# Adaptive-norm transformer block with causal ALiBi attention and FP4-rounded gated FFN

A Trainium2 kernel in Tile, and a series of changes to it. Each change is traced through the code, then its result is given.

The kernel first loads the weights, rounds the feed-forward weights to FP4 blocks with `fp4`, transposes them on the tensor engine, and computes the modulation table `mod`. For each batch it runs causal attention in four head groups: one pass of matmuls takes the row maxima, a second takes the exponentials, the next group's maxima are interleaved through `m_steps`, and the value matmuls and the division are put off through the list `later`. The feed-forward part then normalizes, rounds and transposes 512 rows at a time, and the next batch's `attention_input` is issued in the middle of it. Three PSUM pools of 3, 4 and 1 buffers supply the matmul and transpose outputs, while the SBUF pools `const` and `sb` hold everything else. No semaphore is written by hand: data dependencies and tag slots order the engines, and a slot passes on only after every access to its tile.

## The inputs

The reference program's inputs, by name, type and shape:

~~~text
L0_attn_x: float32 [16, 1024, 256]
L0_attn_q_w: float32 [256, 256]
L0_attn_q_b: float32 [256]
L0_attn_k_w: float32 [256, 256]
L0_attn_k_b: float32 [256]
L0_attn_v_w: float32 [256, 256]
L0_attn_v_b: float32 [256]
L0_attn_o_w: float32 [256, 256]
L0_attn_o_b: float32 [256]
L0_ffn_w_gate: float32 [704, 256]
L0_ffn_w_up: float32 [704, 256]
L0_ffn_w_down: float32 [256, 704]
L0_c: float32 [16, 256]
L0_wmod: float32 [256, 1536]
~~~

## The kernel

This version passes the check below.

~~~python
import math
from contextlib import ExitStack
import concourse.bass as bass
import concourse.tile as tile
from concourse import mybir
from concourse._compat import with_exitstack
from concourse.masks import make_identity
F32 = mybir.dt.float32
I32 = mybir.dt.int32
BF16 = mybir.dt.bfloat16
AF = mybir.ActivationFunctionType
ALU = mybir.AluOpType
AX = mybir.AxisListType
PSUM = bass.MemoryType.PSUM
P = 128
D = 256
H = 16
HD = 16
NG = 4
FF = 704
FH = FF // 2
BLK = 16
EPS = 1e-5
MASKED = -1e30
R_FEAT = 4
R_MAX = R_FEAT + HD
MAGIC = 1.5 * 2.0**22
TIES_DOWN = 1.0 - 2.0**-21
EXPONENT = 0x7F800000
@with_exitstack
def adaln_block(ctx: ExitStack, tc: tile.TileContext, a: dict, out: bass.AP):
    nc = tc.nc
    x_in = a["x"]
    B, S, _ = x_in.shape
    NT = S // P
    NQ = S // 512
    KF = (FF + P - 1) // P
    k_rows = [min(P, FF - k * P) for k in range(KF)]
    const = ctx.enter_context(tc.tile_pool(name="const", bufs=1))
    sb = ctx.enter_context(tc.tile_pool(name="sb", bufs=2))
    ps_s = ctx.enter_context(tc.tile_pool(name="ps_s", bufs=3, space=PSUM))
    ps_g = ctx.enter_context(tc.tile_pool(name="ps_g", bufs=4, space=PSUM))
    ps_v = ctx.enter_context(tc.tile_pool(name="ps_v", bufs=1, space=PSUM))
    def bank(pool=ps_g):
        return pool.tile([P, 512], F32, tag="bank", name="bank")
    def load_x(b):
        t = sb.tile([P, NT, D], F32, tag="x", name="x")
        nc.sync.dma_start(t, x_in[b].rearrange("(t p) d -> p t d", p=P))
        return t
    x_next = load_x(0)
    ident = const.tile([P, P], F32, tag="ident", name="ident")
    make_identity(nc, ident)
    ident16 = const.tile([P, P], BF16, tag="ident16", name="ident16")
    nc.vector.tensor_copy(ident16, ident)
    mask_qk = const.tile([P, P], BF16, tag="mask_qk", name="mask_qk")
    mask_kq = const.tile([P, P], BF16, tag="mask_kq", name="mask_kq")
    for m, sign in ((mask_qk, 1), (mask_kq, -1)):
        mf = sb.tile([P, P], F32, tag="mf", name="mf", bufs=1)
        nc.gpsimd.memset(mf, 0.0)
        nc.gpsimd.affine_select(
            out=mf, in_=mf, compare_op=ALU.is_ge, fill=MASKED, base=0,
            pattern=[[-sign, P]], channel_multiplier=sign,
        )
        nc.vector.tensor_copy(m, mf)
    neg_magic = const.tile([P, 1], F32, tag="neg_magic", name="neg_magic")
    nc.gpsimd.memset(neg_magic, -MAGIC)
    neg_half = const.tile([P, NT], F32, tag="neg_half", name="neg_half")
    nc.gpsimd.memset(neg_half, -0.5)
    def load(name, shape, src, eng=None):
        t = const.tile(list(shape), F32, tag=name, name=name)
        (eng or nc.scalar).dma_start(t, src)
        return t
    wq = load("wq", [P, 2, NG * P], a["wq"].rearrange("(c p) m -> p c m", p=P))
    wk = load("wk", [P, 2, NG * P], a["wk"].rearrange("(c p) m -> p c m", p=P))
    wv = load("wv", [P, 2, D], a["wv"].rearrange("(c p) m -> p c m", p=P))
    wo = load("wo", [P, NG, D], a["wo"].rearrange("(g p) m -> p g m", p=P))
    vb = load("vb", [P, D], a["vb"].partition_broadcast(P))
    tab_q = load("tab_q", [P, NG, 512], a["tab_q"])
    tab_k = load("tab_k", [P, NG, 512], a["tab_k"])
    off_q = load("off_q", [P, NG, NQ], a["off_q"])
    off_k = load("off_k", [P, NG, NQ], a["off_k"])
    bq = load("bq", [P, NG], a["bq"])
    bk = load("bk", [P, NG], a["bk"])
    sel = load("sel", [P, 4], a["sel"])
    scale = 1.0 / math.sqrt(HD)
    nc.vector.tensor_scalar(wq, wq, scale, None, ALU.mult)
    for c in range(NQ):
        nc.vector.scalar_tensor_tensor(
            off_q[:, :, c], bq, scale, off_q[:, :, c], ALU.mult, ALU.add
        )
        nc.vector.tensor_tensor(off_k[:, :, c], bk, off_k[:, :, c], ALU.add)
    v_aug = const.tile([P, NT, H, 2 * HD], F32, tag="v_aug", name="v_aug")
    nc.gpsimd.memset(v_aug, 1.0)
    n_max = []
    for i in range(2):
        t = const.tile([P, NT, P], F32, tag=f"n_max{i}", name=f"n_max{i}")
        nc.gpsimd.memset(t, 0.0)
        n_max.append(t)
    def fp4(v, rows, n):
        v = v[:rows]
        v3 = v.rearrange("p (n b) -> p n b", b=BLK)
        sc = sb.tile([P, 3, 64], F32, tag="sc", name="sc")
        am, r, ns = (sc[:rows, i, :n] for i in range(3))
        nc.vector.tensor_reduce(am, v3, axis=AX.X, op=ALU.max, apply_absolute_value=True)
        nc.vector.tensor_scalar(am, am, 1.0 / 6.0, 1e-12, ALU.mult, ALU.max)
        nc.vector.reciprocal(r, am)
        nc.vector.tensor_scalar(r, r, TIES_DOWN, None, ALU.mult)
        nc.vector.tensor_scalar(ns, am, -1.0, None, ALU.mult)
        nc.vector.tensor_tensor(v3, v3, r.unsqueeze(2).to_broadcast([rows, n, BLK]), ALU.mult)
        e = sb.tile([P, 1024], I32, tag="pt", name="e")[:rows, : n * BLK]
        nc.vector.tensor_scalar(e, v.bitcast(I32), EXPONENT, None, ALU.bitwise_and)
        m = e.bitcast(F32)
        nc.scalar.activation(m, m, AF.Relu, bias=neg_magic[:rows], scale=MAGIC)
        nc.vector.scalar_tensor_tensor(v, m, MAGIC, v, ALU.add, ALU.add)
        nc.vector.scalar_tensor_tensor(v, m, MAGIC, v, ALU.add, ALU.subtract)
        nc.gpsimd.tensor_tensor(v3, v3, ns.unsqueeze(2).to_broadcast([rows, n, BLK]), ALU.mult)
    w_gu = const.tile([P, 2, 2 * FF], F32, tag="w_gu", name="w_gu")
    w_dn = const.tile([P, KF, D], F32, tag="w_dn", name="w_dn")
    for i, w in enumerate((a["w_gate"], a["w_up"])):
        for r in range(KF):
            n = k_rows[r]
            wt = sb.tile([P, D], F32, tag="wt", name="wt")
            nc.sync.dma_start(wt[:n], w[r * P : r * P + n])
            fp4(wt, n, D // BLK)
            tp = bank()
            for c in range(2):
                nc.tensor.transpose(
                    tp[:, c * P : c * P + n], wt[:n, c * P : (c + 1) * P], ident[:n, :n]
                )
            o = i * FF + r * P
            nc.scalar.copy(
                w_gu[:, :, o : o + n],
                tp[:, : 2 * P].rearrange("p (c n) -> p c n", c=2)[:, :, :n],
            )
    for r in range(2):
        wt = sb.tile([P, FF], F32, tag="h", name="wd")
        nc.sync.dma_start(wt, a["w_down"][r * P : (r + 1) * P])
        fp4(wt, P, FF // BLK)
        for k in range(KF):
            n = k_rows[k]
            tp = bank()
            nc.tensor.transpose(tp[:n, :P], wt[:, k * P : k * P + n], ident)
            nc.scalar.copy(w_dn[:n, k, r * P : (r + 1) * P], tp[:n, :P])
    wmod = sb.tile([P, 2, 6 * D], F32, tag="o_t", name="wmod", bufs=1)
    nc.sync.dma_start(wmod, a["wmod"].rearrange("(c p) m -> p c m", p=P))
    c_sb = sb.tile([B, D], F32, tag="wt", name="c_sb")
    nc.sync.dma_start(c_sb, a["c"])
    nc.scalar.activation(c_sb, c_sb, AF.Silu)
    c_t = const.tile([P, 2, B], F32, tag="c_t", name="c_t")
    for c in range(2):
        tp = bank()
        nc.tensor.transpose(tp[:, :B], c_sb[:, c * P : (c + 1) * P], ident[:B, :B])
        nc.scalar.copy(c_t[:, c, :], tp[:, :B])
    mod = const.tile([B, 6, D], F32, tag="mod", name="mod")
    mod_f = mod.rearrange("b m d -> b (m d)")
    for n in range(3):
        mp = bank()
        for c in range(2):
            nc.tensor.matmul(
                mp[:B], lhsT=c_t[:, c, :], rhs=wmod[:, c, n * 512 : (n + 1) * 512],
                start=c == 0, stop=c == 1,
            )
        nc.scalar.copy(mod_f[:, n * 512 : (n + 1) * 512], mp[:B])
    for m in (1, 4):
        nc.vector.tensor_scalar(mod[:, m, :], mod[:, m, :], 1.0, None, ALU.add)
    for m in (2, 5):
        g = mod[:, m, :]
        mag = sb.tile([B, D], F32, tag="mag", name="mag", bufs=1)
        nc.vector.scalar_tensor_tensor(mag, g, -1.0, g, ALU.mult, ALU.max)
        nc.vector.tensor_scalar(mag, mag, 0.25, None, ALU.max)
        nc.vector.tensor_scalar(g, g, 0.0, 2.0, ALU.is_ge, ALU.mult)
        nc.vector.scalar_tensor_tensor(g, g, -1.0, mag, ALU.add, ALU.mult)
    mod_t = const.tile([P, 2, 2, B], F32, tag="mod_t", name="mod_t")
    for m in range(2):
        for c in range(2):
            tp = bank()
            nc.tensor.transpose(tp[:, :B], mod[:, m, c * P : (c + 1) * P], ident[:B, :B])
            nc.scalar.copy(mod_t[:, m, c, :], tp[:, :B])
    def normalized(src, n, dst):
        mv = sb.tile([P, NT, 2], F32, tag="mv", name="mv")
        for t in range(n):
            st = sb.tile([P, 6], F32, tag="st", name="st", bufs=4)
            nc.vector.bn_stats(st, src[:, t, :])
            nc.vector.bn_aggr(mv[:, t, :], st)
        rs = sb.tile([P, NT], F32, tag="rs", name="rs")[:, :n]
        nc.vector.tensor_scalar(rs, mv[:, :n, 1], EPS, None, ALU.add)
        nc.gpsimd.tensor_tensor(rs, rs, neg_half[:, :n], ALU.pow)
        for t in range(n):
            nc.vector.tensor_scalar(
                dst[:, t, :], src[:, t, :], mv[:, t, 0:1], rs[:, t : t + 1],
                ALU.subtract, ALU.mult,
            )
    def attention_input(b, x):
        h_t = sb.tile([P, 2, S], F32, tag="h_t", name="h_t", bufs=1)
        for q in range(NQ):
            hn = sb.tile([P, 4, D], F32, tag="hn", name="hn", bufs=2)
            normalized(x[:, 4 * q : 4 * q + 4, :], 4, hn)
            for c in range(2):
                tp = bank()
                for t in range(4):
                    nc.tensor.transpose(
                        tp[:, t * P : (t + 1) * P], hn[:, t, c * P : (c + 1) * P], ident
                    )
                nc.scalar.activation(
                    h_t[:, c, q * 512 : (q + 1) * 512], tp, AF.Identity,
                    bias=mod_t[:, 0, c, b : b + 1], scale=mod_t[:, 1, c, b : b + 1],
                )
        for t in range(0, NT, 2):
            vp = bank()
            for i in range(2):
                for c in range(2):
                    nc.tensor.matmul(
                        vp[:, i * D : (i + 1) * D],
                        lhsT=h_t[:, c, (t + i) * P : (t + i + 1) * P], rhs=wv[:, c, :],
                        start=c == 0, stop=c == 1,
                    )
            for i in range(2):
                nc.vector.tensor_tensor(
                    v_aug[:, t + i, :, :HD],
                    vp[:, i * D : (i + 1) * D].rearrange("p (h d) -> p h d", d=HD),
                    vb.rearrange("p (h d) -> p h d", d=HD), ALU.add,
                )
        return h_t
    def project(g, h_t):
        q_g = sb.tile([P, S], F32, tag="q_g", name="q_g")
        k_g = sb.tile([P, S], F32, tag="k_g", name="k_g")
        for w, dst, tab, off in ((wq, q_g, tab_q, off_q), (wk, k_g, tab_k, off_k)):
            for n in range(NQ):
                pp = bank()
                for c in range(2):
                    nc.tensor.matmul(
                        pp, lhsT=w[:, c, g * P : (g + 1) * P],
                        rhs=h_t[:, c, n * 512 : (n + 1) * 512],
                        start=c == 0, stop=c == 1,
                    )
                nc.vector.scalar_tensor_tensor(
                    dst[:, n * 512 : (n + 1) * 512], pp, off[:, g, n : n + 1],
                    tab[:, g, :], ALU.add, ALU.add,
                )
        return q_g, k_g
    def maxima_steps(g, q_g, k_g):
        nm = n_max[g % 2]
        part = sb.tile([P, NT, 4, 2], F32, tag="part", name="part")
        def step(qb, kc):
            n = min(512, (qb + 1) * P - kc * 512)
            diag = (qb * P) // 512 == kc
            sc = []
            for j in range(4):
                r = slice(32 * j, 32 * j + 32)
                s = bank()
                nc.tensor.matmul(
                    s[:, :n], lhsT=q_g[r, qb * P : (qb + 1) * P],
                    rhs=k_g[r, kc * 512 : kc * 512 + n], start=True, stop=not diag,
                )
                sc.append(s)
            for j, s in enumerate(sc):
                if diag:
                    nc.tensor.matmul(
                        s[:, n - P : n], lhsT=ident16, rhs=mask_qk, start=False, stop=True
                    )
                c = 32 * j + R_MAX
                dst = nm[:, qb, c : c + 1] if qb < 4 else part[:, qb, j, kc : kc + 1]
                nc.vector.tensor_reduce(dst, s[:, :n], axis=AX.X, op=ALU.max, negate=True)
        return [
            (lambda qb=qb, kc=kc: step(qb, kc))
            for qb in range(NT)
            for kc in range(qb * P // 512 + 1)
        ], part
    def with_maxima(g, q_g, part):
        nm = n_max[g % 2]
        for j in range(4):
            c = 32 * j + R_MAX
            nc.vector.tensor_tensor(
                nm[:, 4:, c], part[:, 4:, j, 0], part[:, 4:, j, 1], ALU.min
            )
        q2 = sb.tile([P, S], F32, tag="q2", name="q2")
        for n in range(NQ):
            tp = bank()
            for i in range(4):
                nc.tensor.transpose(tp[:, i * P : (i + 1) * P], nm[:, 4 * n + i, :], ident)
            cols = slice(n * 512, (n + 1) * 512)
            nc.vector.tensor_tensor(q2[:, cols], tp, q_g[:, cols], ALU.add)
        return q2
    def softmax_steps(g, q2, k_g, o_t):
        av = {}
        def scores(qc, kb):
            q0 = max(0, kb * P - qc * 512)
            diag = kb >= 4 * qc
            pt = sb.tile([P, 4, 512], F32, tag="pt", name="pt")
            for j in range(4):
                r = slice(32 * j, 32 * j + 32)
                s = bank(ps_s)
                nc.tensor.matmul(
                    s[:, q0:], lhsT=k_g[r, kb * P : (kb + 1) * P],
                    rhs=q2[r, qc * 512 + q0 : (qc + 1) * 512], start=True, stop=not diag,
                )
                if diag:
                    nc.tensor.matmul(
                        s[:, q0 : q0 + P], lhsT=ident16, rhs=mask_kq, start=False, stop=True
                    )
                nc.scalar.activation(pt[:, j, q0:], s[:, q0:], AF.Exp)
            return pt, q0
        def values(qc, kb, pt, q0):
            if kb == 0:
                av[qc] = bank(ps_v)
            for j in range(4):
                nc.tensor.matmul(
                    av[qc][32 * j : 32 * j + 32, q0:], lhsT=v_aug[:, kb, 4 * g + j, :],
                    rhs=pt[:, j, q0:], start=kb == 0, stop=kb == 4 * qc + 3,
                )
            if kb == 4 * qc + 3:
                o_s = sb.tile([P, 512], F32, tag="o_s", name="o_s")
                nc.scalar.copy(o_s, av[qc])
                later.append(lambda: sums(qc, o_s))
        def sums(qc, o_s):
            sp = bank()
            for i in range(4):
                nc.tensor.matmul(
                    sp[:, 4 * i : 4 * i + 4], lhsT=o_s[:, i * P : (i + 1) * P], rhs=sel,
                    start=True, stop=True,
                )
            rc = sb.tile([P, 16], F32, tag="rc", name="rc")
            nc.vector.reciprocal(rc, sp[:, :16])
            rx = sb.tile([P, 16, 32], F32, tag="rx", name="rx")
            nc.gpsimd.tensor_copy(rx, rc.unsqueeze(2).to_broadcast([P, 16, 32]))
            later.append(lambda: divide(qc, o_s, rx))
        def divide(qc, o_s, rx):
            rp = bank()
            for i in range(4):
                nc.tensor.transpose(
                    rp[:, i * P : (i + 1) * P],
                    rx[:, 4 * i : 4 * i + 4, :].rearrange("p j r -> p (j r)"), ident,
                )
            nc.vector.tensor_tensor(o_t[:, g, qc * 512 : (qc + 1) * 512], o_s, rp, ALU.mult)
        def step(qc, kb):
            pt, q0 = scores(qc, kb)
            due, later[:] = later[:], []
            for f in due:
                f()
            later.append(lambda: values(qc, kb, pt, q0))
        return [
            (lambda qc=qc, kb=kb: step(qc, kb)) for qc in range(NQ) for kb in range(4 * qc + 4)
        ]
    later = []
    def attention(h_t, o_t):
        q_g, k_g = project(0, h_t)
        steps, part = maxima_steps(0, q_g, k_g)
        for f in steps:
            f()
        q2 = with_maxima(0, q_g, part)
        for g in range(NG):
            k_now = k_g
            m_steps = []
            if g + 1 < NG:
                q_g, k_g = project(g + 1, h_t)
                m_steps, part = maxima_steps(g + 1, q_g, k_g)
            s_steps = softmax_steps(g, q2, k_now, o_t)
            for i, f in enumerate(s_steps):
                f()
                if i < len(m_steps):
                    m_steps[i]()
            if g + 1 < NG:
                q2 = with_maxima(g + 1, q_g, part)
        while later:
            due, later[:] = later[:], []
            for f in due:
                f()
    def modulation(b):
        one = sb.tile([B, P], F32, tag="one", name="one")
        nc.vector.tensor_copy(one, ident[:B, b : b + 1].to_broadcast([B, P]))
        bc = sb.tile([P, 4, D], F32, tag="bc", name="bc", bufs=1)
        for n in range(2):
            mp = bank()
            nc.tensor.matmul(
                mp, lhsT=one, rhs=mod_f[:, 512 + n * 512 : 1024 + n * 512],
                start=True, stop=True,
            )
            nc.scalar.copy(
                bc[:, 2 * n : 2 * n + 2, :], mp.rearrange("p (m d) -> p m d", m=2)
            )
        return bc
    def attention_output(x, o_t, bc):
        for t in range(0, NT, 2):
            op = bank()
            for i in range(2):
                for g in range(NG):
                    nc.tensor.matmul(
                        op[:, i * D : (i + 1) * D],
                        lhsT=o_t[:, g, (t + i) * P : (t + i + 1) * P], rhs=wo[:, g, :],
                        start=g == 0, stop=g == NG - 1,
                    )
            y = sb.tile([P, 2, D], F32, tag="y", name="y")
            nc.vector.tensor_tensor(
                y, op.rearrange("p (t d) -> p t d", t=2),
                bc[:, 0:1, :].to_broadcast([P, 2, D]), ALU.mult,
            )
            nc.vector.tensor_tensor(x[:, t : t + 2, :], x[:, t : t + 2, :], y, ALU.add)
    def ffn_input(x, bc, q):
        hn = sb.tile([P, 4, D], F32, tag="hn2", name="hn2", bufs=1)
        normalized(x[:, 4 * q : 4 * q + 4, :], 4, hn)
        nc.vector.tensor_tensor(hn, hn, bc[:, 2:3, :].to_broadcast([P, 4, D]), ALU.mult)
        nc.vector.tensor_tensor(hn, hn, bc[:, 1:2, :].to_broadcast([P, 4, D]), ALU.add)
        fp4(hn.rearrange("p t d -> p (t d)"), P, 4 * D // BLK)
        return hn
    def ffn_transposed(hn):
        x_t = sb.tile([P, 2, 512], F32, tag="q2", name="x_t")
        for c in range(2):
            tp = bank()
            for t in range(4):
                nc.tensor.transpose(
                    tp[:, t * P : (t + 1) * P], hn[:, t, c * P : (c + 1) * P], ident
                )
            nc.scalar.copy(x_t[:, c, :], tp)
        return x_t
    def ffn_up(x_t, t):
        h = sb.tile([P, FF], F32, tag="h", name="h")
        for f in range(2):
            gp, up = bank(ps_s), bank()
            for dst, o in ((gp, f * FH), (up, FF + f * FH)):
                for c in range(2):
                    nc.tensor.matmul(
                        dst[:, :FH], lhsT=x_t[:, c, t * P : (t + 1) * P],
                        rhs=w_gu[:, c, o : o + FH], start=c == 0, stop=c == 1,
                    )
            cols = slice(f * FH, (f + 1) * FH)
            nc.scalar.activation(h[:, cols], gp[:, :FH], AF.Silu)
            nc.vector.tensor_tensor(h[:, cols], h[:, cols], up[:, :FH], ALU.mult)
        fp4(h, P, FF // BLK)
        return h
    def ffn_down(b, x, bc, t, h):
        h_q = sb.tile([P, KF, P], F32, tag="h_q", name="h_q")
        for k0, k1 in ((0, 4), (4, KF)):
            tp = bank()
            for k in range(k0, k1):
                n = k_rows[k]
                nc.tensor.transpose(
                    tp[:n, (k - k0) * P : (k - k0 + 1) * P], h[:, k * P : k * P + n], ident
                )
            full = [k for k in range(k0, k1) if k_rows[k] == P]
            nc.scalar.copy(
                h_q[:, k0 : k0 + len(full), :],
                tp[:, : len(full) * P].rearrange("p (k n) -> p k n", n=P),
            )
            for k in range(k0 + len(full), k1):
                n = k_rows[k]
                nc.scalar.copy(h_q[:n, k, :], tp[:n, (k - k0) * P : (k - k0 + 1) * P])
        yp = bank()
        for k in range(KF):
            n = k_rows[k]
            nc.tensor.matmul(
                yp[:, :D], lhsT=h_q[:n, k, :], rhs=w_dn[:n, k, :],
                start=k == 0, stop=k == KF - 1,
            )
        y = sb.tile([P, 2, D], F32, tag="y", name="y2")
        nc.vector.tensor_tensor(y[:, 0, :], yp[:, :D], bc[:, 3, :], ALU.mult)
        nc.vector.tensor_tensor(y[:, 1, :], y[:, 0, :], x[:, t, :], ALU.add)
        nc.sync.dma_start(out[b, t * P : (t + 1) * P, :], y[:, 1, :])
    x = x_next
    h_t = attention_input(0, x)
    for b in range(B):
        x_next = load_x(b + 1) if b + 1 < B else None
        o_t = sb.tile([P, NG, S], F32, tag="o_t", name="o_t", bufs=1)
        attention(h_t, o_t)
        bc = modulation(b)
        attention_output(x, o_t, bc)
        hn = ffn_input(x, bc, 0)
        if x_next is not None:
            h_t = attention_input(b + 1, x_next)
        pending = []
        for q in range(NQ):
            x_t = ffn_transposed(hn)
            for t in range(4):
                if t == 1 and q + 1 < NQ:
                    hn = ffn_input(x, bc, q + 1)
                pending.append((4 * q + t, ffn_up(x_t, t)))
                if len(pending) > 1:
                    ffn_down(b, x, bc, *pending.pop(0))
        for one in pending:
            ffn_down(b, x, bc, *one)
        x = x_next
def _layout(i):
    import numpy as np
    def strips(w, at):
        o = np.zeros((H, 32, *w.shape[1:]), np.float32)
        o[:, at : at + HD] = w.reshape(H, HD, *w.shape[1:])
        return o.reshape(H * 32, *w.shape[1:])
    def col(v):
        return np.ascontiguousarray(v.reshape(NG, P, -1).transpose(1, 0, 2))
    t = {k: np.asarray(v) for k, v in i.items()}
    wo = strips(np.ascontiguousarray(t["L0_attn_o_w"].T), 0)
    wo[HD] = t["L0_attn_o_b"]
    start = 2.0 ** (-8.0 / H)
    slopes = np.array([start * start**n for n in range(H)], np.float32)
    coarse = (slopes.view(np.uint32) & np.uint32(0xFFFFF000)).view(np.float32)
    fine = slopes - coarse
    nq = t["L0_attn_x"].shape[1] // 512
    pos = np.arange(512, dtype=np.float32)
    base = 512 * np.arange(nq, dtype=np.float32)
    tabs = {}
    for name, first, sign in (("k", 0, 1.0), ("q", 1, -1.0)):
        tab = np.zeros((H, 32, 512), np.float32)
        off = np.zeros((H, 32, nq), np.float32)
        for row, part in ((first, coarse), (first + 2, fine)):
            tab[:, row] = sign * part[:, None] * pos
            off[:, row] = sign * part[:, None] * base
            tab[:, row + int(sign)] = 1.0
        tab[:, R_MAX] = 1.0 if name == "k" else 0.0
        tabs["tab_" + name] = col(tab.reshape(H * 32, 512))
        tabs["off_" + name] = col(off.reshape(H * 32, nq))
    sel = np.zeros((P, 4), np.float32)
    sel[np.arange(4) * 32 + HD, np.arange(4)] = 1.0
    return {
        "x": t["L0_attn_x"],
        "wq": strips(t["L0_attn_q_w"], R_FEAT).T,
        "wk": strips(t["L0_attn_k_w"], R_FEAT).T,
        "wv": t["L0_attn_v_w"].T,
        "wo": wo,
        "vb": t["L0_attn_v_b"],
        "bq": col(strips(t["L0_attn_q_b"], R_FEAT))[:, :, 0],
        "bk": col(strips(t["L0_attn_k_b"], R_FEAT))[:, :, 0],
        "sel": sel,
        **tabs,
        "w_gate": t["L0_ffn_w_gate"],
        "w_up": t["L0_ffn_w_up"],
        "w_down": t["L0_ffn_w_down"],
        "c": t["L0_c"],
        "wmod": t["L0_wmod"],
    }
def kernel(**inputs):
    import numpy as np
    import concourse.bacc as bacc
    from concourse.bass_utils import run_bass_kernel_spmd
    nc = bacc.Bacc("TRN2", target_bir_lowering=False, num_devices=1)
    arrays, args = {}, {}
    for name, v in _layout(inputs).items():
        v = np.ascontiguousarray(v)
        arrays[f"in_{name}"] = v
        args[name] = nc.dram_tensor(
            f"in_{name}", v.shape, mybir.dt.from_np(v.dtype), kind="ExternalInput"
        ).ap()
    out = nc.dram_tensor("out_0", arrays["in_x"].shape, F32, kind="ExternalOutput").ap()
    with tile.TileContext(nc) as tc:
        adaln_block(tc, args, out)
    r = run_bass_kernel_spmd(nc, [arrays], core_ids=[0])
    return r.results[0]["out_0"]
~~~

## The check

Each version is built for the chip and then run in the instruction-level simulator with its race detector on. The run must end, and the outputs must be finite and agree with the reference within bounds. A version can fail by a data race (a PSUM bank conflict among them), a semaphore race, a deadlock, NaN or inf, wrong values, a read of memory that it has not written, or a refusal by the build. The simulator fills memory that was never written with NaN and refuses most reads of bytes that still belong to an earlier tile. Tile gives a tile its slot at its first write; tiles of one tag take their slots in the order in which the code first writes them, while other ready work may be reordered; a deadlock over slots is found when the kernel is built.

## Change 1, to the kernel above

~~~diff
--- before.py
+++ after.py
@@ -41,8 +41,8 @@
     ps_s = ctx.enter_context(tc.tile_pool(name="ps_s", bufs=3, space=PSUM))
     ps_g = ctx.enter_context(tc.tile_pool(name="ps_g", bufs=4, space=PSUM))
     ps_v = ctx.enter_context(tc.tile_pool(name="ps_v", bufs=1, space=PSUM))
-    def bank(pool=ps_g):
-        return pool.tile([P, 512], F32, tag="bank", name="bank")
+    def bank(pool=None, tag="g"):
+        return (pool or ps_g).tile([P, 512], F32, tag=tag, name="bank")
     def load_x(b):
         t = sb.tile([P, NT, D], F32, tag="x", name="x")
         nc.sync.dma_start(t, x_in[b].rearrange("(t p) d -> p t d", p=P))
@@ -193,7 +193,7 @@
     def attention_input(b, x):
         h_t = sb.tile([P, 2, S], F32, tag="h_t", name="h_t", bufs=1)
         for q in range(NQ):
-            hn = sb.tile([P, 4, D], F32, tag="hn", name="hn", bufs=2)
+            hn = sb.tile([P, 4, D], F32, tag="hn", name="hn", bufs=1)
             normalized(x[:, 4 * q : 4 * q + 4, :], 4, hn)
             for c in range(2):
                 tp = bank()
@@ -287,9 +287,10 @@
             q0 = max(0, kb * P - qc * 512)
             diag = kb >= 4 * qc
             pt = sb.tile([P, 4, 512], F32, tag="pt", name="pt")
+            sc = []
             for j in range(4):
                 r = slice(32 * j, 32 * j + 32)
-                s = bank(ps_s)
+                s = bank(ps_s, "s")
                 nc.tensor.matmul(
                     s[:, q0:], lhsT=k_g[r, kb * P : (kb + 1) * P],
                     rhs=q2[r, qc * 512 + q0 : (qc + 1) * 512], start=True, stop=not diag,
@@ -302,7 +303,7 @@
             return pt, q0
         def values(qc, kb, pt, q0):
             if kb == 0:
-                av[qc] = bank(ps_v)
+                av[qc] = bank(ps_v, "av")
             for j in range(4):
                 nc.tensor.matmul(
                     av[qc][32 * j : 32 * j + 32, q0:], lhsT=v_aug[:, kb, 4 * g + j, :],
@@ -396,7 +397,7 @@
             )
             nc.vector.tensor_tensor(x[:, t : t + 2, :], x[:, t : t + 2, :], y, ALU.add)
     def ffn_input(x, bc, q):
-        hn = sb.tile([P, 4, D], F32, tag="hn2", name="hn2", bufs=1)
+        hn = sb.tile([P, 4, D], F32, tag="hn2", name="hn2", bufs=2)
         normalized(x[:, 4 * q : 4 * q + 4, :], 4, hn)
         nc.vector.tensor_tensor(hn, hn, bc[:, 2:3, :].to_broadcast([P, 4, D]), ALU.mult)
         nc.vector.tensor_tensor(hn, hn, bc[:, 1:2, :].to_broadcast([P, 4, D]), ALU.add)
@@ -415,7 +416,7 @@
     def ffn_up(x_t, t):
         h = sb.tile([P, FF], F32, tag="h", name="h")
         for f in range(2):
-            gp, up = bank(ps_s), bank()
+            gp, up = bank(ps_s, "s"), bank()
             for dst, o in ((gp, f * FH), (up, FF + f * FH)):
                 for c in range(2):
                     nc.tensor.matmul(
@@ -463,15 +464,13 @@
         attention(h_t, o_t)
         bc = modulation(b)
         attention_output(x, o_t, bc)
-        hn = ffn_input(x, bc, 0)
+        hns = [ffn_input(x, bc, q) for q in range(NQ)]
         if x_next is not None:
             h_t = attention_input(b + 1, x_next)
         pending = []
         for q in range(NQ):
-            x_t = ffn_transposed(hn)
+            x_t = ffn_transposed(hns[q])
             for t in range(4):
-                if t == 1 and q + 1 < NQ:
-                    hn = ffn_input(x, bc, q + 1)
                 pending.append((4 * q + t, ffn_up(x_t, t)))
                 if len(pending) > 1:
                     ffn_down(b, x, bc, *pending.pop(0))
@@ -503,7 +502,7 @@
         for row, part in ((first, coarse), (first + 2, fine)):
             tab[:, row] = sign * part[:, None] * pos
             off[:, row] = sign * part[:, None] * base
-            tab[:, row + int(sign)] = 1.0
+            tab[:, row + sign.__int__()] = 1.0
         tab[:, R_MAX] = 1.0 if name == "k" else 0.0
         tabs["tab_" + name] = col(tab.reshape(H * 32, 512))
         tabs["off_" + name] = col(off.reshape(H * 32, nq))
~~~

The change gives PSUM tiles the tags "g", "s" and "av", swaps the buffer counts of `hn` and `hn2`, calls `ffn_input` for every `q` before the next `attention_input`, and adds an unused list `sc`. Two things are to be checked: whether the tags in `ps_s`, `ps_g` and `ps_v` together need at most eight banks, and whether one `hn` slot and two `hn2` slots suffice for the new order.

`ps_s`, `ps_g` and `ps_v` are created with `bufs=3`, `bufs=4` and `bufs=1`. `scores` and `ffn_up` both call `bank(ps_s, "s")`, `values` calls `bank(ps_v, "av")`, and every other call is `bank()`, tag "g" in `ps_g`. A [P, 512] F32 tile is 2 KiB, one bank. Each pool carries one tag, so 3 + 4 + 1 = 8 banks are needed.

In `attention_input` the eight transposes of one `q` are the only readers of its `hn`, and they stand before the next `normalized` writes that tag, so one slot serves. `part` has two `kc` columns, so NQ is 2 and `hns` holds two tiles, one per `hn2` slot. `ffn_transposed(hns[q])` reads both before the next batch's `ffn_input`, and `attention_input` never uses that tag.

The earlier place of the second `ffn_input` changes no value, since `ffn_down` only reads `x` and `bc`. The two tags together still take three 4,096-byte buffers. `sc` is never read, and `sign.__int__()` gives 1 and -1.

Verdict: it passes the check.

Result: the version passed the check.

## Change 2, on top of change 1

This one passes the check and is taken as given; some later changes start from it.

~~~diff
--- before.py
+++ after.py
@@ -300,6 +300,7 @@
                         s[:, q0 : q0 + P], lhsT=ident16, rhs=mask_kq, start=False, stop=True
                     )
                 nc.scalar.activation(pt[:, j, q0:], s[:, q0:], AF.Exp)
+                sc.append(s)
             return pt, q0
         def values(qc, kb, pt, q0):
             if kb == 0:
~~~

## Change 3, to the kernel above

~~~diff
--- before.py
+++ after.py
@@ -396,7 +396,7 @@
             )
             nc.vector.tensor_tensor(x[:, t : t + 2, :], x[:, t : t + 2, :], y, ALU.add)
     def ffn_input(x, bc, q):
-        hn = sb.tile([P, 4, D], F32, tag="hn2", name="hn2", bufs=1)
+        hn = sb.tile([P, 4, D], F32, tag="hn", name="hn2", bufs=2)
         normalized(x[:, 4 * q : 4 * q + 4, :], 4, hn)
         nc.vector.tensor_tensor(hn, hn, bc[:, 2:3, :].to_broadcast([P, 4, D]), ALU.mult)
         nc.vector.tensor_tensor(hn, hn, bc[:, 1:2, :].to_broadcast([P, 4, D]), ALU.add)
~~~

The change moves the tile of `ffn_input` from its own one-buffer tag "hn2" to the tag "hn", whose two buffers `attention_input` also uses. Two things are to be checked: whether both `hn` tiles of `attention_input(b + 1, x_next)` can get slots while the tile from `ffn_input(x, bc, 0)` awaits `ffn_transposed`, and whether `ffn_input(x, bc, q + 1)` gets a slot whose earlier readers have finished.

`ffn_input(x, bc, 0)` writes a tile of tag "hn" whose last readers are the transposes of `ffn_transposed(hn)`, after `attention_input(b + 1, x_next)` in the code. That tile holds one of the two slots throughout `attention_input`. The first `hn` there takes the other slot. Its only readers are the eight transposes of `q` = 0; the earlier banks of `ps_g` and the previous `h_t` are freed by instructions that need neither of these two tiles. They stand before the second `normalized`, so the same slot comes free and the second `hn` takes it. At each first write at most one other tile of the tag is still to be read.

`part` has two `kc` columns, so NQ is 2 and `ffn_input(x, bc, q + 1)` runs once a batch, at `q` = 0 and `t` = 1. By then the code has issued the eight transposes of `ffn_transposed` on the first tile and those of both `attention_input` tiles. No earlier tile has a reader left, so a slot is granted after its accesses end.

Both calls state `bufs=2`, and dropping "hn2" shrinks `sb` by 4,096 bytes.

Verdict: it passes the check.

Result: the version passed the check.

## Change 4, on top of change 2

~~~diff
--- before.py
+++ after.py
@@ -193,7 +193,7 @@
     def attention_input(b, x):
         h_t = sb.tile([P, 2, S], F32, tag="h_t", name="h_t", bufs=1)
         for q in range(NQ):
-            hn = sb.tile([P, 4, D], F32, tag="hn", name="hn", bufs=1)
+            hn = sb.tile([P, 4, D], F32, tag="hn", name="hn", bufs=2)
             normalized(x[:, 4 * q : 4 * q + 4, :], 4, hn)
             for c in range(2):
                 tp = bank()
@@ -398,7 +398,7 @@
             )
             nc.vector.tensor_tensor(x[:, t : t + 2, :], x[:, t : t + 2, :], y, ALU.add)
     def ffn_input(x, bc, q):
-        hn = sb.tile([P, 4, D], F32, tag="hn2", name="hn2", bufs=2)
+        hn = sb.tile([P, 4, D], F32, tag="hn", name="hn2", bufs=2)
         normalized(x[:, 4 * q : 4 * q + 4, :], 4, hn)
         nc.vector.tensor_tensor(hn, hn, bc[:, 2:3, :].to_broadcast([P, 4, D]), ALU.mult)
         nc.vector.tensor_tensor(hn, hn, bc[:, 1:2, :].to_broadcast([P, 4, D]), ALU.add)
~~~

The change puts the tiles of `ffn_input` under the tag "hn" and gives that tag, shared with `attention_input`, two buffers. Two things are to be checked: whether `attention_input(b + 1, x_next)` can get an `hn` slot while both tiles in `hns` await their readers, and whether `ffn_transposed(hns[0])` can get its `ps_g` bank without waiting for the banks that `attention_input` writes earlier in the code.

`hns = [ffn_input(x, bc, q) for q in range(NQ)]` runs first, and NQ is 2 because `part` keeps two `kc` columns. Both tiles now carry the tag "hn" with `bufs=2`, so they occupy both slots. Their last readers are the transposes of `ffn_transposed(hns[q])`, which the code places after `attention_input(b + 1, x_next)`. The first `hn` of that call is written by the `tensor_scalar` in `normalized`; it needs a third slot and waits for `hns[0]`.

`ffn_transposed(hns[0])` writes its `tp` through `bank()`, tag "g" of `ps_g`. Tiles of one tag are first written in code order, and the `tp` tiles of `attention_input` come earlier under "g". Their transposes read the `hn` that has no slot. So `hn` waits for `hns[0]`, `hns[0]` for the transposes in `ffn_transposed`, those for the earlier `tp`, and that `tp` for `hn`.

The circle closes in the first batch. `ffn_down` never gets to read `x`, so both `x` slots stay taken and the `load_x` of a third batch would wait too. `one`, which depends only on `ident`, runs ahead until its two slots are full.

Verdict: it deadlocks.

Result: the version deadlocked.

~~~text
DeadlockException: Deadlock detected!
Tile x_3186 (needed by I-3187, InstDMACopy from kernel.py::48) is waiting for a slot of tag 'x' (without tag= or offset=, a tile's tag is its name) of pool 'sb' (bufs=2); all of that tag's slots are held by x_573, x_70.
Tile one_10351 (needed by I-10352, InstTensorCopy from kernel.py::372) is waiting for a slot of tag 'one' (without tag= or offset=, a tile's tag is its name) of pool 'sb' (bufs=2); all of that tag's slots are held by one_5125, one_7738.
Tile hn_2642 (needed by I-2659, InstTensorScalarPtr from kernel.py::189) is waiting for a slot of tag 'hn' (without tag= or offset=, a tile's tag is its name) of pool 'sb' (bufs=2); all of that tag's slots are held by hn2_2569, hn2_2605.
If the tiles on a line above must be live at the same time, raise bufs= for their tag or give some of them another tag.
[cut]
~~~

## Change 5, to the kernel above

~~~diff
--- before.py
+++ after.py
@@ -396,7 +396,7 @@
             )
             nc.vector.tensor_tensor(x[:, t : t + 2, :], x[:, t : t + 2, :], y, ALU.add)
     def ffn_input(x, bc, q):
-        hn = sb.tile([P, 4, D], F32, tag="hn2", name="hn2", bufs=1)
+        hn = sb.tile([P, 4, D], F32, tag="hn2", name="hn2", bufs=2)
         normalized(x[:, 4 * q : 4 * q + 4, :], 4, hn)
         nc.vector.tensor_tensor(hn, hn, bc[:, 2:3, :].to_broadcast([P, 4, D]), ALU.mult)
         nc.vector.tensor_tensor(hn, hn, bc[:, 1:2, :].to_broadcast([P, 4, D]), ALU.add)
~~~

The change raises the buffer count of the tag "hn2" in `ffn_input` from one to two. Two things are to be checked: whether the pools `const` and `sb` still fit in the usable SBUF of a partition with one more [P, 4, D] F32 buffer, and whether each `hn2` tile keeps its slot until the transposes in `ffn_transposed` have read it.

`part` keeps two `kc` columns and `part[:, 4:, j, 1]` reads the second, so NT is 8 and S is 1024. Per partition, `sb` then needs 16,384 bytes each for "x", "pt" and "o_t"; 8,192 each for "h_t", "hn", "q_g", "k_g", "q2" and now "hn2"; 4,096 each for "o_s", "rx", "y" and "bc"; 6,144 for "h_q"; 5,632 for "h"; and 7,104 for the small tags. The sum is 133,568.

`const` needs at least 81,440: 16,384 for `v_aug`, 16,384 for the two tables, 11,264 for `w_gu`, 12,288 for `wq`, `wk` and `wo`, 8,192 for `n_max`, 12,288 for `w_dn` and `mod`, and 4,640 for the rest. The Trainium skill, page "SBUF — State Buffer", leaves about 208 KiB after the descriptor scratch. The two pools need at least 215,008, so `sb` cannot be placed.

Each "hn2" tile would keep its slot until the transposes of `ffn_transposed` had read it, so the slots are in order; the bytes are not.

Verdict: the build refuses it.

Result: the version was refused by the build.

~~~text
ValueError: Not enough space for pool "sb" with 130.4375 kb per partition, max_allocated=0 in MemoryType.SB. There was 128 kb per partition left
  Pool allocated at kernel.py:40
  line 543, in kernel: adaln_block(tc, args, out)
~~~

## Change 6, on top of change 2

~~~diff
--- before.py
+++ after.py
@@ -417,7 +417,7 @@
     def ffn_up(x_t, t):
         h = sb.tile([P, FF], F32, tag="h", name="h")
         for f in range(2):
-            gp, up = bank(ps_s, "s"), bank()
+            gp, up = bank(ps_s), bank()
             for dst, o in ((gp, f * FH), (up, FF + f * FH)):
                 for c in range(2):
                     nc.tensor.matmul(
~~~

The change drops the tag "s" from the `gp` allocation in `ffn_up`, so that `gp` takes the default tag "g" in the pool `ps_s`. Two things are to be checked: whether the slots of every tag in `ps_s`, `ps_g` and `ps_v` together fit in the eight PSUM banks, and whether each `gp` slot is released by its `Silu` read before a later `gp` needs it.

`ps_s` is created with `bufs=3`, and every tag of a pool has its own set of slots. `scores` calls `bank(ps_s, "s")`, while `ffn_up` now calls `bank(ps_s)`, whose default makes the tag "g". The same name in `ps_g` does not join them, because the pool is a different one. `ps_s` therefore holds three "s" slots and three "g" slots, each [P, 512] F32, which is 2 KiB or one bank: six banks.

The Trainium skill, page "PSUM — Partial Sum Buffer", gives eight banks per partition. Six for `ps_s` leave two. `ps_g`, created next, has its own "g" with `bufs=4` and needs four banks, 8 KiB. It does not fit, and `ps_v` would ask for one more: 6 + 4 + 1 = 11.

The second place is sound. Each `gp` is read by `nc.scalar.activation(h[:, cols], gp[:, :FH], AF.Silu)` in its own trip of `f`, ahead of the next `gp`, so three slots would be plenty. The pools fail on their size, whatever the release order.

Verdict: the build refuses it.

Result: the version was refused by the build.

~~~text
ValueError: Not enough space for pool "ps_g" with 8 kb per partition, max_allocated=0 in MemoryType.PSUM. There was 2 banks left
  Pool allocated at kernel.py:42
  line 543, in kernel: adaln_block(tc, args, out)
~~~

## Change 7, on top of change 2

~~~diff
--- before.py
+++ after.py
@@ -405,7 +405,7 @@
         fp4(hn.rearrange("p t d -> p (t d)"), P, 4 * D // BLK)
         return hn
     def ffn_transposed(hn):
-        x_t = sb.tile([P, 2, 512], F32, tag="q2", name="x_t")
+        x_t = sb.tile([P, 2, 512], F32, tag="x_t", name="x_t")
         for c in range(2):
             tp = bank()
             for t in range(4):
~~~

The change gives the tile `x_t` in `ffn_transposed` its own tag "x_t" in place of the tag "q2" that it shared with `with_maxima`. Two things are to be checked: whether `const` and `sb` still fit in the usable SBUF of a partition with two more [P, 2, 512] F32 buffers, and whether each `x_t` keeps its slot until the last matmul of `ffn_up` has read it.

`x_t` is [P, 2, 512] F32, 4,096 bytes per partition, and `sb` gives a tag two buffers unless told otherwise. The tag "q2" stays, since `with_maxima` still writes it, so "x_t" adds 8,192 bytes. With NT at 8 from the two `kc` columns of `part`, `sb` needs 49,152 for "x", "pt" and "o_t"; 49,152 for "h_t", "hn2", "q_g", "k_g", "q2" and "x_t"; 20,480 for "hn", "o_s", "rx", "y" and "bc"; 11,776 for "h_q" and "h"; and 7,104 for the small tags: 137,664.

`const` holds at least 81,440 bytes, with `v_aug`, `tab_q`, `tab_k` and `w_gu` making 44,032 of them. The Trainium skill, page "SBUF — State Buffer", leaves about 208 KiB usable. The sum is 219,104, so `sb` has too little room after `const`.

As to the slots, the four `ffn_up(x_t, t)` calls of one `q` read its `x_t`, and two buffers cover NQ = 2. That order is sound, but the pool itself cannot be allocated.

Verdict: the build refuses it.

Result: the version was refused by the build.

~~~text
ValueError: Not enough space for pool "sb" with 134.4375 kb per partition, max_allocated=0 in MemoryType.SB. There was 128 kb per partition left
  Pool allocated at kernel.py:40
  line 543, in kernel: adaln_block(tc, args, out)
~~~

## Change 8, on top of change 2

~~~diff
--- before.py
+++ after.py
@@ -398,7 +398,7 @@
             )
             nc.vector.tensor_tensor(x[:, t : t + 2, :], x[:, t : t + 2, :], y, ALU.add)
     def ffn_input(x, bc, q):
-        hn = sb.tile([P, 4, D], F32, tag="hn2", name="hn2", bufs=2)
+        hn = sb.tile([P, 4, D], F32, tag="hn2", name="hn2", bufs=1)
         normalized(x[:, 4 * q : 4 * q + 4, :], 4, hn)
         nc.vector.tensor_tensor(hn, hn, bc[:, 2:3, :].to_broadcast([P, 4, D]), ALU.mult)
         nc.vector.tensor_tensor(hn, hn, bc[:, 1:2, :].to_broadcast([P, 4, D]), ALU.add)
~~~

The change lowers the buffer count of the tag "hn2" in `ffn_input` from two to one, while `hns` still collects the tiles of every `q` ahead of `attention_input`. Two things are to be checked: whether `ffn_transposed(hns[0])` can run and free the slot while the second `ffn_input` waits for it, and whether `attention_input(b + 1, x_next)` can finish meanwhile with the `mv`, `st` and `rs` slots left.

`hns` still asks for two tiles, NQ being 2 from the two `kc` columns of `part`. The first takes the only "hn2" slot. The second `ffn_input` can run `bn_stats`, `bn_aggr` and the `rs` lines, which do not touch `hn`, and stops at the `tensor_scalar` that writes `dst`. `ffn_transposed(hns[0])` needs an `x_t` slot of "q2", whose earlier readers are the finished score matmuls, and "g" banks, which come after those of `attention_input` in code order. `ffn_input` allocates no bank. So once `attention_input` is through, the eight transposes read `hns[0]` and free the slot. The `sc` and "pt" tiles of the stopped call hold back tiles of those tags that the code writes later, in `fp4` and `scores`, and the eight transposes need none of them.

During that stop the second `ffn_input` keeps one of two `mv` and one of two `rs` slots; its `st` tiles are freed by `bn_aggr`. Each `q` of `attention_input` uses the other `mv` and `rs` slot and releases it when its `hn` is written. `attention_input` uses no `sc`, "pt" or "hn2", and its "hn", "h_t" and "g" slots are freed by reads that stand earlier in the code and need no second "hn2" tile, so it finishes and nothing waits in a circle.

Verdict: it passes the check.

Result: the version passed the check.
